# A change to a kernel

A Trainium2 kernel in Tile for eight cores. Each change is traced through the code before it is run; then its result is given, and at the end why.

## The inputs

From the reference program:

~~~python
kernel_name = 'mk_prb_d1_jaxref_r4_92c536'
~~~

The reference program's inputs, by name, type and shape, before any split over the cores:

~~~text
L0_attn_x: bfloat16 [4, 1024, 256]
L0_attn_W_qkv: bfloat16 [256, 768]
L0_attn_b_qkv: bfloat16 [768]
L0_attn_W_out: bfloat16 [256, 256]
L0_attn_b_out: bfloat16 [256]
L0_ffn_w_gate: bfloat16 [16, 256]
L0_ffn_w1_e: bfloat16 [16, 128, 256]
L0_ffn_w3_e: bfloat16 [16, 128, 256]
L0_ffn_w2_e: bfloat16 [16, 256, 128]
L0_ffn_w1_s: bfloat16 [256, 256]
L0_ffn_w3_s: bfloat16 [256, 256]
L0_ffn_w2_s: bfloat16 [256, 256]
~~~

## The kernel

This version passes the check below.

~~~python
import contextlib
import numpy as np
import ml_dtypes
import concourse.bass as bass
import concourse.tile as tile
from concourse import mybir
AF = mybir.ActivationFunctionType
OP = mybir.AluOpType
BF = mybir.dt.bfloat16
F32 = mybir.dt.float32
I32 = mybir.dt.int32
AX = mybir.AxisListType
ET = mybir.EngineType
C0 = 54.0
BMAX = 128.0
MMAX = 10.0
def input_shard_spec():
    return {"L0_attn_x": (("core_a", "core_b"), None, None)}
NCB = 128 + 4 * 128 + 8 + 64
def _tables():
    bf = ml_dtypes.bfloat16
    cb = np.zeros((128, NCB), np.float32)
    cb[:, :128] = np.eye(128)
    for gg in range(2):
        for j in range(4):
            for r in range(16):
                src = 16 * (4 * gg + j)
                cb[src + r, 128 + gg * 256 + 32 * j + r] = 1.0
                rot, sg = (r + 8, -1.0) if r < 8 else (r - 8, 1.0)
                cb[src + rot, 128 + gg * 256 + 128 + 32 * j + r] = sg
                cb[src + r, 640 + 4 * gg + j] = 1.0
                for hg in range(2):
                    g = 2 * hg + gg
                    cb[32 * j + r, 648 + g * 16 + 4 * g + j] = 1.0
    cf = np.zeros((128, 32), np.float32)
    for b in range(4):
        cf[:, 16 + 4 * b : 16 + 5 * b] = 1.0
    for v in range(4):
        cf[32 * v : 32 * v + 32, v % 2] = 1.0
        cf[32 * v : 32 * v + 32, 2 + v % 2] = -1.0
        cf[32 * v + 16, 4] = -4.0 * C0
        cf[32 * v + 16, 5] = 1.0
    inv = 1.0 / 10000.0 ** (np.arange(0, 16, 2, dtype=np.float64) / 16)
    ang = np.arange(1024)[None, :] * inv[:, None]
    cos, sin = np.cos(ang), np.sin(ang)
    tb = np.zeros((128, 2, 1024), np.float32)
    for p in range(128):
        tb[p, 0] = cos[p % 8]
        tb[p, 1] = sin[p % 8]
    return cb.astype(bf), cf, tb.astype(bf)
def kernel(tc: tile.TileContext, ins: dict, outs: list) -> None:
    nc = tc.nc
    cb_np, cf_np, tb_np = _tables()
    cb_d = nc.inline_tensor(cb_np, name="cbt")
    cf_d = nc.inline_tensor(cf_np, name="cft")
    tb_d = nc.inline_tensor(tb_np, name="ropet")
    x2 = ins["L0_attn_x"][0]
    wqkv, bqkv = ins["L0_attn_W_qkv"], ins["L0_attn_b_qkv"]
    wout, bout = ins["L0_attn_W_out"], ins["L0_attn_b_out"]
    wg = ins["L0_ffn_w_gate"]
    w1e, w3e, w2e = ins["L0_ffn_w1_e"], ins["L0_ffn_w3_e"], ins["L0_ffn_w2_e"]
    w1s, w3s, w2s = ins["L0_ffn_w1_s"], ins["L0_ffn_w3_s"], ins["L0_ffn_w2_s"]
    out = outs[0]
    with contextlib.ExitStack() as es:
        cp = es.enter_context(tc.sbuf_pool(name="const", bufs=1))
        wk = es.enter_context(tc.sbuf_pool(name="work", bufs=3))
        pp = es.enter_context(tc.psum_pool(name="ps", bufs=2))
        dp = es.enter_context(tc.tile_pool(name="dram", bufs=1, space=bass.MemoryType.DRAM))
        BUFS = {"s": 2, "g": 1, "u": 1, "a0": 1, "a1": 1}
        def ps(shape, dtype, tag, name):
            return pp.tile(shape, dtype, tag=tag, bufs=BUFS[tag], name=name)
        xt = cp.tile([128, 8, 256], BF, name="xt")
        cb = cp.tile([128, NCB], BF, name="cb")
        brow = cp.tile([6, 128], BF, name="brow")
        cf = cp.tile([128, 32], F32, name="cf")
        wn = cp.tile([128, 2, 768], BF, name="wn")
        tb = cp.tile([128, 2, 1024], BF, name="tb")
        bor = cp.tile([1, 256], BF, name="bor")
        wo = cp.tile([128, 2, 256], BF, name="wo")
        w1T = cp.tile([128, 2, 18 * 128], BF, name="w1T")
        w3T = cp.tile([128, 2, 18 * 128], BF, name="w3T")
        wx = cp.tile([128, 2, 18 * 128], BF, name="wx")
        w2T = cp.tile([128, 18, 256], BF, name="w2T")
        wgT = cp.tile([128, 2, 16], BF, name="wgT")
        xrT = cp.tile([128, 2, 512], BF, name="xrT")
        tq = cp.tile([128, 2, 512], BF, name="tq")
        xo = cp.tile([128, 4, 256], BF, name="xo")
        ones = cp.tile([128, 128], BF, name="ones")
        warm = cp.tile([128, 1], F32, name="warm")
        epst = cp.tile([128, 1], F32, name="epst")
        zb = cp.tile([128, 512], BF, name="zb")
        w1f = w1e[:, :, :].rearrange("e f h -> (e f) h")
        w3f = w3e[:, :, :].rearrange("e f h -> (e f) h")
        w2f = w2e[:, :, :].rearrange("e h f -> (e h) f")
        mv = cp.tile([128, 8, 2], F32, name="mv")
        rstd = cp.tile([128, 8], F32, name="rstd")
        nmr = cp.tile([128, 8], F32, name="nmr")
        xn = cp.tile([128, 8, 256], BF, name="xn")
        mhalf = cp.tile([128, 4], F32, name="mhalf")
        def root(b):
            sl = slice(4 * b, 4 * b + 4)
            nc.vector.tensor_scalar(out=rstd[:, sl], in0=mv[:, sl, 1], scalar1=1e-5, scalar2=None, op0=OP.add)
            nc.gpsimd.tensor_tensor(out=rstd[:, sl], in0=rstd[:, sl], in1=mhalf[:], op=OP.pow)
        def norm(b, tiles):
            sl = slice(4 * b, 4 * b + 4)
            nc.vector.scalar_tensor_tensor(out=nmr[:, sl], in0=mv[:, sl, 0], scalar=-1.0, in1=rstd[:, sl], op0=OP.mult, op1=OP.mult)
            for i in tiles:
                nc.vector.tensor_scalar(
                    out=xn[:, i, :], in0=xt[:, i, :], scalar1=rstd[:, i : i + 1], scalar2=nmr[:, i : i + 1],
                    op0=OP.mult, op1=OP.add,
                )
        def norm_act(tiles):
            for i in tiles:
                nc.scalar.activation(out=xn[:, i, :], in_=xt[:, i, :], func=AF.Identity, scale=rstd[:, i : i + 1], bias=nmr[:, i : i + 1])
        with tc.manual_schedule(engines={ET.SP, ET.Activation, ET.Pool, ET.DVE}):
            for b in range(4):
                eng = (nc.sync, nc.scalar)[b % 2]
                eng.dma_start(out=xt[:, 2 * b : 2 * b + 2, :], in_=x2[b * 256 : (b + 1) * 256, :].rearrange("(t p) c -> p t c", p=128))
            nc.gpsimd.dma_start(out=cb[:], in_=cb_d[:, :])
            nc.gpsimd.dma_start(out=brow[:], in_=bqkv[:].rearrange("(o n) -> o n", n=128))
            nc.scalar.dma_start(out=cf[:], in_=cf_d[:, :])
            nc.scalar.dma_start(out=wn[:], in_=wqkv[:, :].rearrange("(k p) n -> p k n", p=128))
            nc.scalar.dma_start(out=tb[:], in_=tb_d[:, :, :])
            nc.scalar.dma_start(out=wo[:], in_=wout[:, :].rearrange("(k p) n -> p k n", p=128))
            nc.scalar.dma_start(out=bor[:], in_=bout[:].rearrange("(o n) -> o n", o=1))
            nc.vector.memset(epst[:], 0.0)
            nc.vector.memset(mhalf[:], -0.5)
            nc.vector.memset(zb[:], 0.0)
            nc.vector.memset(ones[:], 1.0)
            nc.scalar.activation(out=warm[:], in_=epst[:], func=AF.Tanh)
            pid = nc.partition_id()
            half = pid % 2
            own = half * 512
            nc.gpsimd.dma_start(out=tq[:], in_=tb_d[:, :, bass.ds(own, 512)])
            st = cp.tile([128, 8, 6], F32, name="st")
            for i in range(8):
                nc.vector.bn_stats(out=st[:, i, :], in_=xt[:, i, :])
                if i > 0:
                    nc.vector.bn_aggr(out=mv[:, i - 1, :], in_=st[:, i - 1, :])
                if i == 4:
                    root(0)
            nc.vector.bn_aggr(out=mv[:, 7, :], in_=st[:, 7, :])
            root(1)
            nc.gpsimd.dma_start(out=xo[:], in_=x2[bass.ds(own, 512), :].rearrange("(t p) c -> p t c", p=128))
            nc.sync.dma_start_transpose(out=xrT[:], in_=x2[bass.ds(own, 512), :])
            nc.sync.dma_start_transpose(out=wgT[:], in_=wg[:, :])
            nc.sync.dma_start_transpose(out=w1T[:, :, 2048:2304], in_=w1s[:, :])
            nc.sync.dma_start_transpose(out=w3T[:, :, 2048:2304], in_=w3s[:, :])
            nc.sync.dma_start_transpose(out=w2T[:, 16:18, :], in_=w2s[:, :])
            def swap(c0, c1):
                nc.sync.dma_start(out=wx[0:64, :, c0:c1], in_=w1T[64:128, :, c0:c1])
                nc.sync.dma_start(out=wx[64:128, :, c0:c1], in_=w3T[0:64, :, c0:c1])
            for q in range(4):
                nc.sync.dma_start_transpose(out=w1T[:, :, q * 512 : (q + 1) * 512], in_=w1f[q * 512 : (q + 1) * 512, :])
                nc.sync.dma_start_transpose(out=w3T[:, :, q * 512 : (q + 1) * 512], in_=w3f[q * 512 : (q + 1) * 512, :])
                if q == 0:
                    swap(2048, 2304)
                nc.sync.dma_start_transpose(
                    out=w2T[:, q * 4 : (q + 1) * 4, :].rearrange("p e h -> p (e h)").rearrange("p (o n) -> p o n", o=1),
                    in_=w2f[q * 1024 : (q + 1) * 1024, :],
                )
                if q > 0:
                    swap(q * 512 - 512, q * 512)
            swap(1536, 2048)
        ident = cb[:, 0:128]
        bm8 = cb[:, 640:648]
        def sel(gg, s):
            return cb[:, 128 + gg * 256 + s * 128 : 256 + gg * 256 + s * 128]
        acc = [ps([128, 512], F32, f"a{r}", f"acc{r}") for r in range(2)]
        for r in range(2):
            nc.tensor.matmul(acc[r][:], lhsT=zb[64 * r : 64 * r + 64, 0:128], rhs=zb[64 * r : 64 * r + 64, :], start=True, stop=True)
        xnT = cp.tile([128, 2, 1024], BF, name="xnT")
        bcol = cp.tile([128, 8], F32, name="bcol")
        xoT = cp.tile([128, 2, 512], BF, name="xoT")
        xs = cp.tile([128, 2, 512], BF, name="xs")
        def warmup(k):
            for i in range(k):
                nc.tensor.matmul(acc[i % 2][:], lhsT=zb[:, 0:128], rhs=zb[:], start=True, stop=True)
        def tpose(b):
            for k in range(2):
                pt = ps([128, 512], BF, "gu"[k], "pt")
                for i in range(4):
                    nc.tensor.transpose(pt[:, i * 128 : (i + 1) * 128], xn[:, 4 * b + i, k * 128 : (k + 1) * 128], ident)
                if b == 1:
                    nc.vector.tensor_copy(out=xnT[:, k, b * 512 : (b + 1) * 512], in_=pt[:])
                else:
                    nc.scalar.copy(out=xnT[:, k, b * 512 : (b + 1) * 512], in_=pt[:])
        Qz = cp.tile([128, 4, 2, 512], BF, name="Qz")
        Kf = cp.tile([128, 4, 1024], BF, name="Kf")
        sq = [cp.tile([128, 1536], BF, name=f"sq{h}") for h in range(2)]
        ksum = cp.tile([128, 4, 2], F32, name="ksum")
        mq = cp.tile([16, 4], F32, name="mq")
        kqb = [cp.tile([128, 1536], BF, name=f"kqb{h}") for h in range(2)]
        kr = [cp.tile([128, 2, 1024], BF, name=f"kr{h}") for h in range(2)]
        qr = [cp.tile([128, 2, 512], BF, name=f"qr{h}") for h in range(2)]
        Qf = [cp.tile([128, 512], BF, name=f"Qf{g}") for g in range(4)]
        def kproj(hg, hf, dst):
            for k in range(2):
                nc.tensor.matmul(dst, lhsT=wn[:, k, 256 + hg * 128 : 384 + hg * 128], rhs=xnT[:, k, hf * 512 : (hf + 1) * 512], start=(k == 0), stop=(k == 1))
        def qproj(hg, dst):
            for k in range(2):
                nc.tensor.matmul(dst, lhsT=wn[:, k, hg * 128 : (hg + 1) * 128], rhs=xoT[:, k, :], start=(k == 0), stop=(k == 1))
        def kbias(hg, hf, src):
            nc.scalar.activation(out=kqb[hg][:, 512 + hf * 512 : 1024 + hf * 512], in_=src, func=AF.Identity, bias=bcol[:, 2 + hg : 3 + hg])
        def qbias(hg, cs, src):
            nc.scalar.activation(out=kqb[hg][:, cs], in_=src[:, cs], func=AF.Identity, bias=bcol[:, hg : hg + 1])
        def krope(hg, hf):
            hs = slice(hf * 512, hf * 512 + 512)
            nc.vector.tensor_tensor(out=kr[hg][:, :, hs], in0=kqb[hg][:, 512 + hf * 512 : 1024 + hf * 512].unsqueeze(1).to_broadcast([128, 2, 512]), in1=tb[:, :, hs], op=OP.mult)
        def qrope(hg, cs):
            nc.vector.tensor_tensor(out=qr[hg][:, :, cs], in0=kqb[hg][:, cs].unsqueeze(1).to_broadcast([128, 2, cs.stop - cs.start]), in1=tq[:, :, cs], op=OP.mult)
        def ksel(hg, hf, dsts):
            for s in range(2):
                for gg in range(2):
                    rs = slice(64 * gg, 64 * gg + 64)
                    nc.tensor.matmul(dsts[gg], lhsT=sel(gg, s)[rs], rhs=kr[hg][rs, s, hf * 512 : hf * 512 + 512], start=(s == 0), stop=(s == 1))
        def qsel(hg, cs, dsts):
            for s in range(2):
                for gg in range(2):
                    rs = slice(64 * gg, 64 * gg + 64)
                    nc.tensor.matmul(dsts[gg][:, cs], lhsT=sel(gg, s)[rs], rhs=qr[hg][rs, s, cs], start=(s == 0), stop=(s == 1))
        def kfin(g, hf, src):
            nc.scalar.activation(out=Kf[:, g, hf * 512 : hf * 512 + 512], in_=src, func=AF.Identity, bias=cf[:, 5:6], accum_out=ksum[:, g, hf : hf + 1])
        def qfin(g, cs, src):
            nc.vector.tensor_scalar(out=Qf[g][:, cs], in0=src[:, cs], scalar1=cf[:, 4:5], scalar2=None, op0=OP.add)
        def mask(g, cs, eng=nc.vector):
            for jj in range(2):
                eng.tensor_scalar(out=Qz[:, g, jj, cs], in0=Qf[g][:, cs], scalar1=cf[:, jj : jj + 1], scalar2=None, op0=OP.mult)
        def squares(hg):
            nc.gpsimd.tensor_tensor(out=sq[hg][:], in0=kqb[hg][:], in1=kqb[hg][:], op=OP.mult)
        def guard_a():
            pn = ps([128, 12, 16], F32, "u", "pn")
            for hg in range(2):
                for i in range(12):
                    nc.tensor.matmul(pn[:, i, hg * 8 : hg * 8 + 8], lhsT=sq[hg][:, i * 128 : (i + 1) * 128], rhs=bm8, start=True, stop=True)
            mx = cp.tile([128, 2, 16], BF, name="mx")
            nc.vector.tensor_reduce(out=mx[:, 0, :], in_=pn[:, 0:4, :].rearrange("p t h -> p h t"), axis=AX.X, op=OP.max)
            nc.vector.tensor_reduce(out=mx[:, 1, :], in_=pn[:, 4:12, :].rearrange("p t h -> p h t"), axis=AX.X, op=OP.max)
            ks2 = cp.tile([128, 4], BF, name="ks2")
            kss = cp.tile([128, 4], F32, name="kss")
            nc.vector.tensor_tensor(out=kss[:], in0=ksum[:, :, 0], in1=ksum[:, :, 1], op=OP.add)
            nc.vector.tensor_scalar(out=kss[:], in0=kss[:], scalar1=BMAX / MMAX / 1024.0, scalar2=None, op0=OP.mult)
            nc.vector.tensor_tensor(out=ks2[:], in0=kss[:], in1=kss[:], op=OP.mult)
            return mx, ks2
        def guard_b(mx, ks2):
            pnt = ps([16, 512], BF, "u", "pnt")
            for s in range(2):
                nc.tensor.transpose(pnt[:, s * 128 : s * 128 + 128], mx[:, s, :], ident)
            pkb = ps([16, 8], F32, "g", "pkb")
            for g in range(4):
                nc.tensor.matmul(pkb[:, 0:1], lhsT=cb[:, 648 + g * 16 : 664 + g * 16], rhs=ks2[:, g : g + 1], start=(g == 0), stop=(g == 3))
            nc.vector.tensor_reduce(out=mq[:, 0:2], in_=pnt[:, 0:256].rearrange("p (s n) -> p s n", s=2), axis=AX.X, op=OP.max)
            nc.vector.tensor_tensor(out=mq[:, 2:3], in0=mq[:, 1:2], in1=pkb[:, 0:1], op=OP.max)
            nc.vector.tensor_tensor(out=mq[:, 3:4], in0=mq[:, 0:1], in1=mq[:, 2:3], op=OP.mult)
            fl = cp.tile([16, 1], BF, name="fl")
            nc.vector.tensor_scalar(out=fl[:], in0=mq[:, 3:4], scalar1=(4.0 * BMAX) ** 2, scalar2=None, op0=OP.is_lt)
            return fl
        fi = cp.tile([1, 1], I32, name="fi")
        def guard_c(fl):
            pf = ps([1, 8], F32, "u", "pf")
            nc.tensor.matmul(pf[:, 0:1], lhsT=fl[:], rhs=ones[0:16, 0:1], start=True, stop=True)
            nc.vector.tensor_copy(out=fi[:], in_=pf[:, 0:1])
        def true_max():
            idf = wk.tile([128, 128], F32, name="idf", bufs=1)
            nc.vector.tensor_copy(out=idf[:], in_=ident)
            M = wk.tile([128, 4, 128], F32, name="M", bufs=1)
            nc.vector.memset(M[:], 0.0)
            Kl, Ql = Kf[:].rearrange("p g k -> p (g k)"), Qz[:].rearrange("p g j q -> p (g j q)")
            with tc.For_i(0, 4) as g:
                kg, qg = sq[0][:, 0:1024], sq[1][:, 0:1024]
                nc.vector.tensor_copy(out=kg, in_=Kl[:, bass.ds(g * 1024, 1024)])
                nc.vector.tensor_copy(out=qg, in_=Ql[:, bass.ds(g * 1024, 1024)])
                for j in range(4):
                    rs = slice(64 * (j // 2), 64 * (j // 2) + 64)
                    for qt in range(4):
                        sp = ps([128, 2, 512], F32, "s", "sp")
                        for hf in range(2):
                            nc.tensor.matmul(
                                sp[:, hf, :], lhsT=qg[rs, j % 2 * 512 + qt * 128 : j % 2 * 512 + qt * 128 + 128],
                                rhs=kg[rs, hf * 512 : hf * 512 + 512], start=True, stop=True,
                            )
                        nc.vector.tensor_reduce(out=M[:, qt, 32 * j + 16 : 32 * j + 17], in_=sp[:].rearrange("p a b -> p (a b)"), axis=AX.X, op=OP.max)
                MT = ps([128, 512], F32, "s", "MT")
                for qt in range(4):
                    nc.tensor.transpose(MT[:, qt * 128 : (qt + 1) * 128], M[:, qt, :], idf[:])
                for jj in range(2):
                    qd = Ql[:, bass.ds(g * 1024 + jj * 512, 512)]
                    nc.vector.scalar_tensor_tensor(out=qd, in0=MT[:], scalar=cf[:, 2 + jj : 3 + jj], in1=qd, op0=OP.mult, op1=OP.add)
        def again(w, n):
            Kl, Vl = Kf[:].rearrange("p g k -> p (g k)"), Va[:].rearrange("p t h d -> p (t h d)")
            for r in range(2):
                nc.tensor.matmul(acc[r][:], lhsT=zb[64 * r : 64 * r + 64, 0:128], rhs=zb[64 * r : 64 * r + 64, :], start=True, stop=True)
            with tc.For_i(0, n) as kt:
                s = ps([128, 2, 512], F32, "s", "s")
                kg = wk.tile([128, 128], BF, name="kg1", bufs=2)
                vg = wk.tile([128, 68], BF, name="vg", bufs=2)
                nc.vector.tensor_copy(out=kg[:], in_=Kl[:, bass.ds(kt * 128 + w * 1024, 128)])
                nc.vector.tensor_copy(out=vg[:], in_=Vl[:, bass.ds(kt * 272 + w * 68, 68)])
                for r in range(2):
                    rs = slice(64 * r, 64 * r + 64)
                    nc.tensor.matmul(s[:, r, :], lhsT=kg[rs, :], rhs=Qz[rs, w, :, 0:256], start=True, stop=True)
                p = kr[0][:, 0, :]
                nc.scalar.activation(out=p, in_=s[:].rearrange("p a b -> p (a b)"), func=AF.Exp, scale=0.25)
                for b in range(8):
                    o = 256 + b * 17
                    for r in range(2):
                        rs = slice(64 * r, 64 * r + 64)
                        nc.tensor.matmul(
                            acc[r][:, o : o + 17], lhsT=p[rs, b * 128 : (b + 1) * 128],
                            rhs=vg[rs, b // 2 * 17 : b // 2 * 17 + 17], start=False, stop=True, skip_group_check=True,
                        )
        cbc = [cp.tile([128, 4, 2, 16, 32], BF, name=f"cbc{c}") for c in range(2)]
        def gate():
            pg = ps([128, 128], F32, "u", "pg")
            for i in range(4):
                for k in range(2):
                    nc.tensor.matmul(pg[:, i * 16 : (i + 1) * 16], lhsT=xrT[:, k, i * 128 : (i + 1) * 128], rhs=wgT[:, k, :], start=(k == 0), stop=(k == 1))
            for k in range(2):
                nc.tensor.matmul(pg[:, 64:80], lhsT=ones[:], rhs=wgT[:, k, :], start=(k == 0), stop=(k == 1))
            yield
            V, G = nc.vector, nc.gpsimd
            pgs = cp.tile([128, 5, 16], F32, name="pgs")
            V.tensor_copy(out=pgs[:], in_=pg[:, 0:80].rearrange("p (t e) -> p t e", e=16))
            yield
            mo = cp.tile([128, 4, 2], F32, name="mo")
            nc.vector.tensor_copy(out=mo[:], in_=mv[:, bass.ds(half * 4, 4), :])
            yield
            ro = cp.tile([128, 4], F32, name="ro")
            nc.vector.tensor_copy(out=ro[:], in_=rstd[:, bass.ds(half * 4, 4)])
            yield
            lg = cp.tile([128, 4, 16], F32, name="lg")
            V.tensor_tensor(out=lg[:], in0=pgs[:, 4:5, :].to_broadcast([128, 4, 16]), in1=mo[:, :, 0:1].to_broadcast([128, 4, 16]), op=OP.mult)
            yield
            V.tensor_tensor(out=lg[:], in0=pgs[:, 0:4, :], in1=lg[:], op=OP.subtract)
            yield
            V.tensor_tensor(out=lg[:], in0=lg[:], in1=ro[:].unsqueeze(2).to_broadcast([128, 4, 16]), op=OP.mult)
            yield
            nc.scalar.activation(out=lg[:], in_=lg[:], func=AF.Tanh, scale=0.5)
            yield
            sc = cp.tile([128, 4, 4, 4], F32, name="sc")
            scf = sc[:].rearrange("p t g e -> p (t g e)")
            V.tensor_scalar(out=scf, in0=lg[:].rearrange("p t e -> p (t e)"), scalar1=0.5, scalar2=0.5, op0=OP.mult, op1=OP.add)
            yield
            s2 = scf.rearrange("p (n a b) -> p n a b", a=2, b=2)
            hi = cp.tile([128, 16, 2], F32, name="hi")
            lo = cp.tile([128, 16, 2], F32, name="lo")
            V.tensor_tensor(out=hi[:], in0=s2[:, :, :, 0], in1=s2[:, :, :, 1], op=OP.max)
            yield
            V.tensor_tensor(out=lo[:], in0=s2[:, :, :, 0], in1=s2[:, :, :, 1], op=OP.min)
            yield
            V.tensor_tensor(out=lo[:], in0=hi[:], in1=lo[:], op=OP.add)
            yield
            gs = cp.tile([128, 4, 4], F32, name="gs")
            gsf = gs[:].rearrange("p t g -> p (t g)")
            gt1 = cp.tile([128, 16], F32, name="gt1")
            V.tensor_tensor(out=gt1[:], in0=lo[:, :, 0], in1=lo[:, :, 1], op=OP.max)
            yield
            V.tensor_tensor(out=gsf, in0=hi[:, :, 0], in1=hi[:, :, 1], op=OP.add)
            yield
            V.tensor_tensor(out=gsf, in0=gsf, in1=gt1[:], op=OP.max)
            yield
            rk = cp.tile([128, 4, 4], F32, name="rk")
            gtc = cp.tile([128, 4, 4, 4], F32, name="gtc")
            eqc = cp.tile([128, 4, 4, 4], F32, name="eqc")
            ga, gb = gs[:].unsqueeze(2).to_broadcast([128, 4, 4, 4]), gs[:].unsqueeze(3).to_broadcast([128, 4, 4, 4])
            V.tensor_tensor(out=gtc[:], in0=ga, in1=gb, op=OP.is_gt)
            yield
            V.tensor_tensor(out=eqc[:], in0=ga, in1=gb, op=OP.is_equal)
            yield
            V.tensor_tensor(out=eqc[:], in0=eqc[:], in1=cf[:, 16:32].rearrange("p (b a) -> p b a", a=4).unsqueeze(1).to_broadcast([128, 4, 4, 4]), op=OP.mult)
            yield
            V.tensor_tensor(out=gtc[:], in0=gtc[:], in1=eqc[:], op=OP.add)
            yield
            V.tensor_reduce(out=rk[:], in_=gtc[:], axis=AX.X, op=OP.add)
            yield
            al = cp.tile([128, 4, 4], F32, name="al")
            V.tensor_scalar(out=al[:], in0=rk[:], scalar1=1.5, scalar2=None, op0=OP.is_lt)
            yield
            mk = cp.tile([128, 4, 16], F32, name="mk")
            V.scalar_tensor_tensor(
                out=mk[:].rearrange("p t (g e) -> p t g e", e=4), in0=sc[:], scalar=1.0,
                in1=al[:].unsqueeze(3).to_broadcast([128, 4, 4, 4]), op0=OP.add, op1=OP.mult,
            )
            yield
            m8 = cp.tile([128, 4, 8], F32, name="m8")
            rep = cp.tile([128, 4, 16], F32, name="rep")
            for i in range(4):
                V.max(out=m8[:, i, :], in_=mk[:, i, :])
                yield
            V.memset(m8[:, :, 4:8], -4.0)
            yield
            for i in range(4):
                V.match_replace(out=rep[:, i, :], in_to_replace=m8[:, i, :], in_values=mk[:, i, :], imm_value=-2.0)
                yield
            cw = cp.tile([128, 4, 16], F32, name="cw")
            V.scalar_tensor_tensor(out=cw[:], in0=rep[:], scalar=-2.0, in1=sc[:].rearrange("p t g e -> p t (g e)"), op0=OP.is_equal, op1=OP.mult)
            yield
            ws = cp.tile([128, 4], F32, name="ws")
            V.tensor_reduce(out=ws[:], in_=cw[:], axis=AX.X, op=OP.add)
            yield
            V.tensor_scalar(out=ws[:], in0=ws[:], scalar1=1e-6, scalar2=2.0, op0=OP.add, op1=OP.mult)
            yield
            V.reciprocal(out=ws[:], in_=ws[:])
            yield
            cwb = cp.tile([128, 4, 16], BF, name="cwb")
            V.tensor_tensor(out=cwb[:], in0=cw[:], in1=ws[:].unsqueeze(2).to_broadcast([128, 4, 16]), op=OP.mult)
            yield
            cT = cp.tile([128, 2, 32], BF, name="cT")
            V.transpose(out=cT[:].rearrange("p c k -> p (c k)"), in_=cwb[:].rearrange("p t e -> p (t e)"))
            yield
            cd = dp.tile([2, 128, 32], BF, name="cd")
            G.dma_start(out=cd[:].rearrange("c r k -> r c k"), in_=cT[:])
            for c in range(2):
                G.dma_start(
                    out=cbc[c][:].rearrange("p a t e k -> p (a t e k)"),
                    in_=cd[c].rearrange("r k -> (r k)").rearrange("(o n) -> o n", o=1).to_broadcast([128, 4096]),
                )
        gate_ops = gate()
        def adv(k):
            for _ in range(k):
                next(gate_ops, None)
        Va = cp.tile([128, 8, 16, 17], BF, name="Va")
        nc.gpsimd.memset(Va[:, :, :, 16:17], 1.0)
        def vproj(i, tag):
            pv_ = ps([128, 2, 256], F32, tag, "pv_")
            for a in range(2):
                for k in range(2):
                    nc.tensor.matmul(pv_[:, a, :], lhsT=xnT[:, k, (i + a) * 128 : (i + a + 1) * 128], rhs=wn[:, k, 512:768], start=(k == 0), stop=(k == 1))
            nc.vector.tensor_copy(out=Va[:, i : i + 2, :, 0:16], in_=pv_[:].rearrange("p a (h d) -> p a h d", d=16))
        xres = cp.tile([128, 4, 256], F32, name="xres")
        bvT = cp.tile([128, 2, 128], BF, name="bvT")
        def bvt():
            for k in range(2):
                nc.vector.tensor_scalar(out=bvT[:, k, :], in0=ones[:], scalar1=bcol[:, 4 + k : 5 + k], scalar2=None, op0=OP.mult)
        def residual():
            pbo = ps([128, 256], F32, "u", "pbo")
            for k in range(2):
                nc.tensor.matmul(pbo[:], lhsT=bvT[:, k, :], rhs=wo[:, k, :], start=(k == 0), stop=False)
            nc.tensor.matmul(pbo[:], lhsT=ones[0:1, :], rhs=bor[0:1, :], start=False, stop=True)
            brd = cp.tile([128, 256], F32, name="brd")
            nc.scalar.copy(out=brd[:], in_=pbo[:])
            for i in range(4):
                nc.gpsimd.tensor_tensor(out=xres[:, i, :], in0=xo[:, i, :], in1=brd[:], op=OP.add)
        def gu_mm(gp, up, e, a, ts):
            for kk in range(4):
                for r, dst in ((0, gp), (1, up)):
                    src, w = (xoT, (w1T, w3T)[r]) if kk % 2 == r else (xs, wx)
                    rs = slice(64 * r, 64 * r + 64)
                    nc.tensor.matmul(dst[:, a, :], lhsT=w[rs, kk // 2, e * 128 : (e + 1) * 128], rhs=src[rs, kk // 2, ts], start=(kk == 0), stop=(kk == 3))
        def silu_u(gp, up, out_, shape, comb):
            uc = wk.tile(shape, BF, name="uc")
            if comb is None:
                nc.vector.tensor_scalar(out=uc[:], in0=up[:], scalar1=0.5, scalar2=None, op0=OP.mult)
            else:
                nc.vector.tensor_tensor(
                    out=uc[:].rearrange("p e (a k) -> p a e k", k=32), in0=up[:].rearrange("p e (a k) -> p a e k", k=32), in1=comb, op=OP.mult
                )
            t = wk.tile(shape, BF, name="t")
            nc.scalar.activation(out=t[:], in_=gp[:], func=AF.Tanh, scale=0.5)
            gc = wk.tile(shape, BF, name="gc")
            nc.vector.tensor_tensor(out=gc[:], in0=gp[:], in1=uc[:], op=OP.mult)
            nc.vector.scalar_tensor_tensor(out=out_, in0=t[:], scalar=1.0, in1=gc[:], op0=OP.add, op1=OP.mult)
        fresh = [True, True]
        ytile = [None]
        def y_mm(h, a, ts, e):
            for r in range(2):
                rs = slice(64 * r, 64 * r + 64)
                nc.tensor.matmul(acc[r][:, 0:256], lhsT=h[rs, a, ts], rhs=w2T[rs, e, :], start=fresh[r], stop=True, skip_group_check=True)
                fresh[r] = False
        hsh = [cp.tile([128, 2, 256], BF, name=f"hsh{c}") for c in range(2)]
        class Shared:
            def __init__(self, c):
                self.c = c
            def first(self):
                self.gp = ps([128, 2, 256], F32, "g", "gps")
                self.up = ps([128, 2, 256], F32, "u", "ups")
                gu_mm(self.gp, self.up, 16, 0, slice(self.c * 256, (self.c + 1) * 256))
            def second(self):
                gu_mm(self.gp, self.up, 17, 1, slice(self.c * 256, (self.c + 1) * 256))
            def act(self):
                silu_u(self.gp, self.up, hsh[self.c][:], [128, 2, 256], None)
            def third(self):
                pass
        class Group:
            def __init__(self, n):
                self.t, self.q = n // 4, n % 4
                self.ts = slice(self.t * 128, self.t * 128 + 128)
            def first(self):
                self.gp = ps([128, 4, 128], F32, "g", "gp")
                self.up = ps([128, 4, 128], F32, "u", "up")
                for a in range(2):
                    gu_mm(self.gp, self.up, 4 * self.q + a, a, self.ts)
            def second(self):
                for a in range(2, 4):
                    gu_mm(self.gp, self.up, 4 * self.q + a, a, self.ts)
            def act(self):
                self.h = wk.tile([128, 4, 128], BF, name="h", bufs=8)
                silu_u(self.gp, self.up, self.h[:], [128, 4, 128], cbc[self.t // 2][:, :, self.t % 2, 4 * self.q : 4 * self.q + 4, :])
            def third(self):
                assert ytile[0] in (None, self.t)
                ytile[0] = self.t
                if self.q == 0:
                    for a in range(2):
                        y_mm(hsh[self.t // 2], a, slice((self.t % 2) * 128, (self.t % 2) * 128 + 128), 16 + a)
                for a in range(4):
                    y_mm(self.h, a, slice(0, 128), 4 * self.q + a)
        chunks = [(0, 2), (2, 1), (3, 1)]
        mine = [cp.tile([128, nq, 256], BF, name=f"mine{c}") for c, (_, nq) in enumerate(chunks)]
        every = [cp.tile([128, 8, nq * 256], BF, name=f"every{c}") for c, (_, nq) in enumerate(chunks)]
        on = [cp.tile([128, nq, 256], BF, name=f"on{c}") for c, (_, nq) in enumerate(chunks)]
        its = [(c, w, kt) for c, (_, nq) in enumerate(chunks) for w in range(2 * nq) for kt in range(8)]
        ptile = {}
        def scores(n):
            c, w, kt = its[n]
            q0, nq = chunks[c]
            ng = 2 // nq
            s = ps([128, 2, 512], F32, "s", "s")
            for i in range(ng):
                g = w * ng + i
                for r in range(2):
                    rs = slice(64 * r, 64 * r + 64)
                    nc.tensor.matmul(
                        s[:, r, i * 256 : i * 256 + 512 // ng], lhsT=Kf[rs, g, kt * 128 : (kt + 1) * 128],
                        rhs=Qz[rs, g, :, q0 * 128 : (q0 + nq) * 128], start=True, stop=True,
                    )
            return s
        def exps(n, s, p=None):
            p = wk.tile([128, 1024], BF, name="p", bufs=8) if p is None else p
            nc.scalar.activation(out=p[:], in_=s[:].rearrange("p a b -> p (a b)"), func=AF.Exp, scale=0.25)
            ptile[n] = p
        def pvs(n):
            c, w, kt = its[n]
            nq = chunks[c][1]
            p = ptile.pop(n)
            for b in range(8):
                if nq == 2:
                    head, slot = 4 * w + b // 2, b
                else:
                    slot = 4 * (b // 2 % 2) + 2 * (b // 4) + b % 2
                    head = 8 * w + slot
                o = 256 + slot * 17
                for r in range(2):
                    rs = slice(64 * r, 64 * r + 64)
                    nc.tensor.matmul(acc[r][:, o : o + 17], lhsT=p[rs, b * 128 : (b + 1) * 128], rhs=Va[rs, kt, head, :], start=fresh[r], stop=True, skip_group_check=True)
                    fresh[r] = False
            if kt == 7:
                evac(c, w, n == 63)
        def evac(c, w, last):
            nq = chunks[c][1]
            pa = wk.tile([128, 392], F32, name="pa", bufs=2)
            lo = 0 if ytile[0] is not None and not last else 256
            nc.vector.tensor_copy(out=pa[:, lo:], in_=acc[0][:, lo:392])
            nc.vector.tensor_tensor(out=pa[:, lo:], in0=acc[1][:, lo:392], in1=pa[:, lo:], op=OP.add)
            po_ = pa[:, 256:392].rearrange("p (j q d) -> p j q d", j=8 // nq, q=nq)
            rl = wk.tile([128, 8 // nq, nq], F32, name="rl")
            nc.vector.reciprocal(out=rl[:], in_=po_[:, :, :, 16])
            wd = 128 // nq
            for q in range(nq):
                nc.vector.tensor_tensor(
                    out=on[c][:, q, w * wd : (w + 1) * wd].rearrange("p (j d) -> p j d", d=16), in0=po_[:, :, q, 0:16],
                    in1=rl[:, :, q : q + 1].to_broadcast([128, 8 // nq, 16]), op=OP.mult,
                )
            if ytile[0] is not None and not last:
                yx = xres[:, ytile[0], :]
                nc.gpsimd.tensor_tensor(out=yx, in0=pa[:, 0:256], in1=yx, op=OP.add)
                ytile[0] = None
            fresh[:] = [True, True]
        oTs = [cp.tile([128, 2, nq, 128], BF, name=f"oT{c}") for c, (_, nq) in enumerate(chunks)]
        def out_t(c, ks, tag):
            nq = chunks[c][1]
            pt2 = ps([128, len(ks), nq, 128], BF, tag, "pt2")
            for i, k in enumerate(ks):
                for q in range(nq):
                    nc.tensor.transpose(pt2[:, i, q, :], on[c][:, q, k * 128 : (k + 1) * 128], ident)
            return pt2
        def out_c(c, ks, pt2):
            nc.vector.tensor_copy(out=oTs[c][:, ks[0] : ks[-1] + 1], in_=pt2[:])
        def out_mm(c, ks, po):
            for q in range(chunks[c][1]):
                for k in ks:
                    nc.tensor.matmul(po[:, q, :], lhsT=oTs[c][:, k, q, :], rhs=wo[:, k, :], start=(k == 0), stop=(k == 1))
        def out_add(c, po):
            q0, nq = chunks[c]
            nc.vector.tensor_tensor(out=mine[c][:], in0=po[:], in1=xres[:, q0 : q0 + nq, :], op=OP.add)
        def out_a(c):
            out_c(c, (0, 1), out_t(c, (0, 1), "u"))
        def out_b(c):
            po = ps([128, chunks[c][1], 256], F32, "u", "po")
            out_mm(c, (0, 1), po)
            out_add(c, po)
            send(c)
        def send(c):
            q0, nq = chunks[c]
            with tc.collective(replica_groups=[list(range(8))], shared_outs=[every[c][:]], sems=1) as cc:
                (recv,) = cc.sems
                inc = cc.remote_dma_broadcast_einops(every[c][:], mine[c][:].rearrange("p q f -> p (q f)"), remote_sem=recv, repeat="R p f -> S p R f")
                cc.wait_inc(recv, inc, acquire=[every[c][:]])
            ov = out[:, :, :].rearrange("b t f -> (b t) f").rearrange("(r q p) f -> p r q f", r=8, q=4)
            for q in range(nq):
                nc.sync.dma_start(out=ov[:, :, q0 + q, :], in_=every[c][:, :, q * 256 : (q + 1) * 256])
        C0s, C1s, ALL = slice(0, 256), slice(256, 512), slice(0, 512)
        with tc.manual_schedule(engines={ET.PE, ET.Activation, ET.DVE}):
            warmup(14)
            pb = ps([128, 8], BF, "s", "pb")
            nc.tensor.transpose(pb[:, 0:6], brow[:], ident[0:6, 0:6])
            nc.vector.tensor_copy(out=bcol[:, 0:6], in_=pb[:, 0:6])
            bvt()
            norm(0, range(0, 4))
            norm(1, range(4, 6))
            norm_act(range(6, 8))
            tpose(0)
            warmup(2)
            tpose(1)
            warmup(1)
            pk = ps([128, 2, 512], F32, "s", "pk")
            kproj(0, 0, pk[:, 0, :])
            kbias(0, 0, pk[:, 0, :])
            nc.vector.tensor_copy(out=xoT[:], in_=xnT[:, :, bass.ds(own, 512)])
            pq = ps([128, 512], F32, "g", "pq")
            qproj(0, pq[:])
            kproj(0, 1, pk[:, 1, :])
            qbias(0, C0s, pq)
            kbias(0, 1, pk[:, 1, :])
            krope(0, 0)
            qrope(0, C0s)
            krope(0, 1)
            qbias(0, C1s, pq)
            warmup(2)
            nc.gpsimd.dma_start(out=xs[0:64], in_=xoT[64:128])
            nc.gpsimd.dma_start(out=xs[64:128], in_=xoT[0:64])
            adv(2)
            pk0 = ps([128, 2, 512], F32, "s", "pk0")
            pqs = [ps([128, 512], F32, "gu"[gg], "pqs") for gg in range(2)]
            ksel(0, 0, [pk0[:, 0, :], acc[0][:]])
            qsel(0, C0s, pqs)
            ksel(0, 1, [pk0[:, 1, :], acc[1][:]])
            kfin(0, 0, pk0[:, 0, :])
            qfin(0, C0s, pqs[0])
            mask(0, C0s)
            kfin(0, 1, pk0[:, 1, :])
            qrope(0, C1s)
            qsel(0, C1s, pqs)
        groups = [Group(n) for n in range(16)]
        start = [14 + int(2.75 * u) for u in range(17)]
        shared_start = {0: 10, 1: start.pop(8)}
        ready = [18, 20, 23, 26, 34, 35, 37, 38, 43, 45, 47, 51, 58, 59, 60, 62]
        at = {}
        def later(n, f, ph=3):
            at.setdefault(n, []).append((f, ph))
        def ffn(gr, n):
            later(n, gr.first, 1)
            later(n + 1, gr.second, 1)
            later(n + 1, gr.act, 2)
        for c in range(2):
            ffn(Shared(c), shared_start[c])
        for m, gr in enumerate(groups):
            ffn(gr, start[m])
            later(ready[m], gr.third, 1)
            if m in (1, 7, 11):
                later(ready[m], lambda c={1: 0, 7: 1, 11: 2}[m], gr=gr: nc.gpsimd.tensor_copy(out=every[c][:, 0, 0:4], in_=gr.h[:, 0, 0:4]), 1)
        later(35, lambda: out_a(0))
        later(43, lambda: out_b(0))
        later(51, lambda: out_a(1))
        later(57, lambda: out_b(1))
        def q_rest():
            qfin(0, C1s, pqs[0])
            qfin(1, ALL, pqs[1])
            mask(1, ALL, nc.gpsimd)
            mask(0, C1s)
            squares(0)
            adv(5)
        def k1_in():
            for hf in range(2):
                kfin(1, hf, acc[hf][:])
        def v_in(i):
            vproj(i, "g")
            adv(1 if i == 0 else 3)
            vproj(i + 2, "u")
            adv(0 if i == 0 else 3)
        def k_in():
            for hf in range(2):
                t = ps([128, 512], F32, "gu"[hf], "pk")
                kproj(1, hf, t[:])
                kbias(1, hf, t[:])
                adv(4)
                krope(1, hf)
        def q_in():
            t = ps([128, 512], F32, "g", "pq")
            qproj(1, t[:])
            qbias(1, ALL, t)
            residual()
            adv(5)
            qrope(1, ALL)
            adv(4)
            squares(1)
        def k_sel(hf):
            ts = [ps([128, 512], F32, "gu"[gg], "pks") for gg in range(2)]
            ksel(1, hf, [t[:] for t in ts])
            for gg in range(2):
                kfin(2 + gg, hf, ts[gg][:])
            adv(8)
        def q_sel():
            ts = [ps([128, 512], F32, "gu"[gg], "pqs") for gg in range(2)]
            qsel(1, ALL, ts)
            for gg in range(2):
                qfin(2 + gg, ALL, ts[gg])
                adv(2)
            mask(3, ALL, nc.gpsimd)
            mask(2, ALL)
            adv(2)
        later(0, k1_in, 1)
        later(0, q_rest)
        later(1, lambda: v_in(0))
        later(2, lambda: v_in(4))
        later(5, lambda: adv(100))
        later(3, k_in)
        later(4, q_in)
        later(6, lambda: k_sel(0))
        later(7, lambda: k_sel(1))
        later(8, q_sel)
        gd = []
        later(12, lambda: gd.append(guard_a()))
        later(13, lambda: gd.append(guard_b(*gd[0])))
        later(13, lambda: guard_c(gd[1]))
        def filler(k):
            for i in range(k):
                for r in range(2):
                    rs = slice(64 * r, 64 * r + 64)
                    nc.tensor.matmul(acc[r][:, 392:512], lhsT=zb[rs, 0:128], rhs=zb[rs, 0:120], start=False, stop=True, skip_group_check=True)
        for n in range(2, 14):
            later(n, lambda: filler(6), 0)
        def step(n, sn):
            fs = at.get(n, [])
            end, late = n > 0 and n % 8 == 0, n % 8 < 3 and n > 2
            if end:
                if n == 64:
                    out_c(2, (0,), out_t(2, (0,), "g"))
                    po2.append(ps([128, 1, 256], F32, "u", "po"))
                    out_mm(2, (0,), po2[0])
                pvs(n - 1)
            if n + 1 < 64 and sn is None:
                sn = scores(n + 1)
            for ph in range(4):
                for f, k in fs:
                    if k == ph:
                        f()
                if ph == 0 and n >= 1 and not late:
                    while len(ptile) > 1 + (n < 4):
                        pvs(min(ptile))
                if ph == 1 and n + 1 < 64:
                    exps(n + 1, sn)
            if late and n % 8 == 2:
                while len(ptile) > 2:
                    pvs(min(ptile))
        def fallback(w):
            keep = dict(ptile)
            assert sorted(keep) == [w - 2, w - 1]
            good = nc.values_load(fi[0:1, 0:1], engines=[ET.PE, ET.Activation, ET.DVE, ET.Pool, ET.SP], min_val=0, max_val=16)
            with tc.If(good < 16, preferred_fallthrough_block=False):
                true_max()
                again(0, 8)
                evac(0, 0, False)
                again(1, w - 10)
                for n in (w - 2, w - 1):
                    exps(n, scores(n), keep[n])
                fresh[:] = [False, False]
            ptile.update(keep)
        W = 15
        po2 = []
        with tc.manual_schedule(engines={ET.PE, ET.Activation, ET.DVE}):
            exps(0, scores(0))
            for n in range(W):
                step(n, None)
        fallback(W + 1)
        with tc.manual_schedule(engines={ET.PE, ET.Activation}):
            for n in range(W, 65):
                step(n, None)
            pt2 = out_t(2, (1,), "g")
            yx = xres[:, 3, :]
            nc.vector.tensor_tensor(out=yx, in0=acc[0][:, 0:256], in1=yx, op=OP.add)
            out_c(2, (1,), pt2)
            nc.vector.tensor_tensor(out=yx, in0=acc[1][:, 0:256], in1=yx, op=OP.add)
            out_mm(2, (1,), po2[0])
            out_add(2, po2[0])
            send(2)
~~~

## The check

Each version is built for the chip and then run in the instruction-level simulator with its race detector on. The run must end, and the outputs must be finite and agree with the reference within bounds. A version can fail by a data race, a semaphore race, a deadlock, NaN or inf, wrong values, a read of memory that it has not written, or a refusal by the build. The simulator fills memory that was never written with NaN and refuses most reads of bytes that still belong to an earlier tile. Tile gives a tile its slot at its first write; tiles of one tag take their slots in the order in which the code first writes them, while other ready work may be reordered; a deadlock over slots is found when the kernel is built. The race detector takes semaphore waits and drains, with what follows from them, as order. Queue order serves between TensorE's matmuls and transposes, except in the row-tile case below; on another engine it does not order a compute instruction's write after an earlier compute instruction's read, whatever the distance. It also counts as data races, when nothing orders them, two engines on one PSUM bank and 32-partition quadrant, reads included; two matmuls from different row tiles of one tiling mode into one bank and quadrant; and two Pool instructions in which different Q7 cores both read or both write the same 16 partitions, the cores being counted from each operand's start partition. A wait on an engine's compute instruction covers its earlier compute instructions. Most reads of SBUF or PSUM bytes last written under another tensor's name are refused, padding included.

## Change 1, to the kernel above

~~~diff
--- before.py
+++ after.py
@@ -457,8 +457,10 @@
                 )
             t = wk.tile(shape, BF, name="t")
             nc.scalar.activation(out=t[:], in_=gp[:], func=AF.Tanh, scale=0.5)
+            gb = wk.tile(shape, BF, name="gb")
+            nc.vector.tensor_copy(out=gb[:], in_=gp[:])
             gc = wk.tile(shape, BF, name="gc")
-            nc.vector.tensor_tensor(out=gc[:], in0=gp[:], in1=uc[:], op=OP.mult)
+            nc.vector.tensor_tensor(out=gc[:], in0=gb[:], in1=uc[:], op=OP.mult)
             nc.vector.scalar_tensor_tensor(out=out_, in0=t[:], scalar=1.0, in1=gc[:], op0=OP.add, op1=OP.mult)
         fresh = [True, True]
         ytile = [None]
@@ -494,7 +496,7 @@
                 for a in range(2, 4):
                     gu_mm(self.gp, self.up, 4 * self.q + a, a, self.ts)
             def act(self):
-                self.h = wk.tile([128, 4, 128], BF, name="h", bufs=8)
+                self.h = wk.tile([128, 4, 128], BF, name="h", bufs=6)
                 silu_u(self.gp, self.up, self.h[:], [128, 4, 128], cbc[self.t // 2][:, :, self.t % 2, 4 * self.q : 4 * self.q + 4, :])
             def third(self):
                 assert ytile[0] in (None, self.t)
@@ -525,7 +527,7 @@
                     )
             return s
         def exps(n, s, p=None):
-            p = wk.tile([128, 1024], BF, name="p", bufs=8) if p is None else p
+            p = wk.tile([128, 1024], BF, name="p", bufs=6) if p is None else p
             nc.scalar.activation(out=p[:], in_=s[:].rearrange("p a b -> p (a b)"), func=AF.Exp, scale=0.25)
             ptile[n] = p
         def pvs(n):
@@ -624,11 +626,20 @@
             krope(0, 0)
             qrope(0, C0s)
             krope(0, 1)
+            pk1 = ps([128, 2, 512], F32, "s", "pk1")
+            kproj(1, 0, pk1[:, 0, :])
+            kproj(1, 1, pk1[:, 1, :])
+            pq1 = ps([128, 512], F32, "u", "pq1")
+            qproj(1, pq1[:])
+            kbias(1, 0, pk1[:, 0, :])
+            kbias(1, 1, pk1[:, 1, :])
             qbias(0, C1s, pq)
-            warmup(2)
+            qbias(1, ALL, pq1)
             nc.gpsimd.dma_start(out=xs[0:64], in_=xoT[64:128])
             nc.gpsimd.dma_start(out=xs[64:128], in_=xoT[0:64])
             adv(2)
+            squares(0)
+            squares(1)
             pk0 = ps([128, 2, 512], F32, "s", "pk0")
             pqs = [ps([128, 512], F32, "gu"[gg], "pqs") for gg in range(2)]
             ksel(0, 0, [pk0[:, 0, :], acc[0][:]])
@@ -641,9 +652,9 @@
             qrope(0, C1s)
             qsel(0, C1s, pqs)
         groups = [Group(n) for n in range(16)]
-        start = [14 + int(2.75 * u) for u in range(17)]
-        shared_start = {0: 10, 1: start.pop(8)}
-        ready = [18, 20, 23, 26, 34, 35, 37, 38, 43, 45, 47, 51, 58, 59, 60, 62]
+        start = [14 + 3 * m - (m > 2) for m in range(16)]
+        shared_start = {0: 8, 1: 11}
+        ready = [18, 21, 26, 27, 34, 35, 36, 39, 42, 45, 50, 51, 58, 59, 60, 63]
         at = {}
         def later(n, f, ph=3):
             at.setdefault(n, []).append((f, ph))
@@ -658,8 +669,8 @@
             later(ready[m], gr.third, 1)
             if m in (1, 7, 11):
                 later(ready[m], lambda c={1: 0, 7: 1, 11: 2}[m], gr=gr: nc.gpsimd.tensor_copy(out=every[c][:, 0, 0:4], in_=gr.h[:, 0, 0:4]), 1)
-        later(35, lambda: out_a(0))
-        later(43, lambda: out_b(0))
+        later(36, lambda: out_a(0))
+        later(42, lambda: out_b(0))
         later(51, lambda: out_a(1))
         later(57, lambda: out_b(1))
         def q_rest():
@@ -667,32 +678,19 @@
             qfin(1, ALL, pqs[1])
             mask(1, ALL, nc.gpsimd)
             mask(0, C1s)
-            squares(0)
             adv(5)
+            krope(1, 0)
+            adv(1)
+            krope(1, 1)
+            qrope(1, ALL)
         def k1_in():
             for hf in range(2):
                 kfin(1, hf, acc[hf][:])
         def v_in(i):
             vproj(i, "g")
-            adv(1 if i == 0 else 3)
+            adv(4)
             vproj(i + 2, "u")
-            adv(0 if i == 0 else 3)
-        def k_in():
-            for hf in range(2):
-                t = ps([128, 512], F32, "gu"[hf], "pk")
-                kproj(1, hf, t[:])
-                kbias(1, hf, t[:])
-                adv(4)
-                krope(1, hf)
-        def q_in():
-            t = ps([128, 512], F32, "g", "pq")
-            qproj(1, t[:])
-            qbias(1, ALL, t)
-            residual()
-            adv(5)
-            qrope(1, ALL)
             adv(4)
-            squares(1)
         def k_sel(hf):
             ts = [ps([128, 512], F32, "gu"[gg], "pks") for gg in range(2)]
             ksel(1, hf, [t[:] for t in ts])
@@ -712,16 +710,15 @@
         later(0, q_rest)
         later(1, lambda: v_in(0))
         later(2, lambda: v_in(4))
-        later(5, lambda: adv(100))
-        later(3, k_in)
-        later(4, q_in)
-        later(6, lambda: k_sel(0))
-        later(7, lambda: k_sel(1))
-        later(8, q_sel)
+        later(3, lambda: adv(100))
+        later(3, lambda: k_sel(0))
+        later(4, lambda: k_sel(1))
+        later(5, q_sel)
         gd = []
-        later(12, lambda: gd.append(guard_a()))
-        later(13, lambda: gd.append(guard_b(*gd[0])))
-        later(13, lambda: guard_c(gd[1]))
+        later(6, lambda: gd.append(guard_a()))
+        later(7, lambda: gd.append(guard_b(*gd[0])))
+        later(8, lambda: guard_c(gd[1]), 0)
+        later(10, residual)
         def filler(k):
             for i in range(k):
                 for r in range(2):
~~~

### Trace

1. The diff by hunk.
- `silu_u`: new SBUF tile `gb` (pool `wk`, 3 slots, bf16). `gp` is copied into it, and `gc` now multiplies `gb` by `uc`.
- `h`: 8 slots become 6.
- `p`: 8 slots become 6.
- Prologue: `pk1` (tag "s") and `pq1` (tag "u"); K and Q projections and biases of head group 1; `warmup(2)` removed; both `squares` moved here.
- `start`, `shared_start`, `ready`: new tables.
- `out_a(0)` 35 to 36, `out_b(0)` 43 to 42.
- `q_rest` takes the ropes of group 1; `k_in` and `q_in` are removed; the `adv` counts change.
- `adv(100)`, `k_sel`, `q_sel` and the guards move earlier; `residual` moves to step 10.

2. `gb`. Is the operand legal? `nc.vector.tensor_copy(out=gb[:], in_=gp[:])` has one PSUM input and an SBUF output. The later `tensor_tensor` has two SBUF inputs, both starting at partition 0, so the quadrant hang that the Trainium skill describes for VectorE does not apply. ScalarE's Tanh and this copy both read the bank of `gp`. The skill's PSUM page counts even two reads as a collision, but Tile serializes two engines on one bank of a tensor, and the old multiply already read `gp` there. The extra bf16 rounding precedes a product that was bf16 already, so it is small. The `ga, gb` in `gate` are Python locals and share no tile.

3. Space. `gb` adds 3 x 1024 = 3072 B per partition; `p` gives back 2 x 2048 and `h` 2 x 1024. The net is 3072 B less. PSUM stays at 4+1+1+1+1 = 8 banks.

4. Six `p` slots: how many are live? At n=7 phase 0 drains to {7}, then `exps(8)` gives {7,8}. At n=8 `pvs(7)` leaves {8}, then {8,9}. n=9 gives three; n=10 gives {8,9,10,11} and then drains to two. The peak is 4. `exps(n+1)` reuses the slot of n-5, already popped. After step 14 the dict is {14,15}, so `assert sorted(keep) == [w - 2, w - 1]` holds with w=16.

5. Six `h` slots. `start` = 14,17,20,22,25,28,31,34,37,40,43,46,49,52,55,58, with `act` one step later. Group m needs `third` of m-6 to be earlier: m=6 writes at 32 against 18; m=10 at 44 against 34; m=12 at 50 against 36; m=15 at 59 against 45. Each `third` follows its own `act`: 18 after 15, 26 after 21, 39 after 35, 63 after 59. The Pool copies at 21, 39 and 51 read `h` of m=1, 7, 11, whose slots return at m=7 (35), 13 (53) and none. No cycle forms.

6. The y windows. `evac` runs at steps 24, 32, 40, 48, 56 and 64, and resets `ytile`. Token tile 0 uses 18, 21 | 26, 27; tile 1 uses 34, 35, 36, 39; tile 2 uses 42, 45 | 50, 51; tile 3 uses 58, 59, 60, 63. No window mixes two tiles, so `assert ytile[0] in (None, self.t)` holds. Could a second start flag clear the other group's bits? At 42 and 50 the third now precedes the deferred `pvs`. The shared list `fresh` gives start=True only to the first matmul per bank after an evacuation; later columns find clear bits and overwrite, which is the idiom the skill's PSUM page allows.

7. Outputs. Chunk 0 has iterations 0 to 31, evacuated by step 32, so `out_a(0)` at 36 has all of `on[0]`. `out_b(0)` at 42 needs `xres` 0 and 1, whose last addition is in the evacuation of 40. `out_b(1)` at 57 follows the evacuation of 56.

8. Tags "g" and "u" hold one slot each. Is any tile still open when the next is written? Groups hold them from start phase 1 to start+1 phase 2. `out_a(0)` at 36 phase 3 lies between act 35 and start 37; `out_b(0)` at 42 between 41 and 43; 51 between 50 and 52; 57 between 56 and 58. Early on: `v_in` 1 and 2, `k_sel` 3 and 4, `q_sel` 5, `pn` 6, `pnt`/`pkb` 7, `pf` at 8 phase 0, `Shared(0)` 8 phase 1 to 9, `pbo` 10, `Shared(1)` 11 to 12, group 0 from 14. Every holder is consumed in program order before the next. Group 0 stays open across `fallback`, which allocates PSUM under "s" only.

9. Prologue slots. Tag "s" goes `pb`, `pk`, `pk1`, `pk0`. `pk1` needs the `bcol` copy; `pk0` needs `kbias(0, 1)`; both are written earlier. "u" goes `pt`, `pq1`, `pg`, `pqs[1]`; `qbias(1, ALL, pq1)` precedes `adv(2)`, and the second `adv` step copies `pg` out before `qsel`. `ALL` is assigned just above this block.

10. Moved readers. `qproj(1)` reads `xoT` after its copy; `kproj(1, 1)` reads `xnT` after `tpose(1)`; `bcol` is filled first. All 1536 columns of each `kqb` are written before `squares`. The removed `warmup(2)` only wrote `acc`, and `ksel` restarts those banks. `krope(1)` and `qrope(1)` at step 0 precede `k_sel(0)` at 3.

11. Guard and gate. `guard_a` at 6 needs `ksum` for all four groups: `k_sel` at 3 and 4 closes that. `gd[0]` and `gd[1]` exist before `guard_c` at 8. `adv(100)` at 3 exhausts the generator, so `cbc` is written before group 0's `act` at 15. `true_max` and `again` overwrite `sq` and `kr[0]`, whose normal readers end by step 6.

12. Row tiles. `ksel` in `k_sel` writes "g" from rows 0-63 and "u" from rows 64-127, with engine reads between uses. `filler` keeps acc[r] on row tile r, and `k1_in` has read `acc` before step 2. No pair is left unordered.

13. `Shared(1)` moves from 36 to 11 and may stall for weights. The SP transposes and swaps that feed it depend on no compute, so this costs time only. `hsh[1]` is a constant tile and lasts until 42.

14. Forecast: nothing found fails. The riskiest access is the reuse of `h` with 6 slots, closed by the `ready` values in step 5; next are the single-slot "g"/"u" hand-overs of step 8. A pass is expected.

Verdict before the run: it passes the check (chance of passing: 84 in 100).

### Result

The version passed the check.

## Why change 1 passed

A near version deadlocked:

~~~text
concourse.bass_interp.DeadlockException: Deadlock detected!
Tile pf_1064 (needed by I-1065, InstMatmult from kernel.py::261) is waiting for a slot of tag 'u' of pool 'ps' (bufs=1); all of that tag's slots are held by up_1045.
If the tiles on a line above must be live at the same time, raise bufs= for their tag or give some of them another tag.
Core 0, ins I-1066, InstTensorCopy from kernel.py::262 deadlocked waiting for instruction I-1065, InstMatmult from kernel.py::261 to complete in instruction I-1066
Core 0, ins I-1068, InstMatmult from kernel.py::524 deadlocked waiting for instruction I-1065, InstMatmult from kernel.py::261 to start in instruction I-1068
[cut]
~~~

From that version to this one:

~~~diff
--- before.py
+++ after.py
@@ -639,4 +639,6 @@
             nc.gpsimd.dma_start(out=xs[64:128], in_=xoT[0:64])
             adv(2)
+            squares(0)
+            squares(1)
             pk0 = ps([128, 2, 512], F32, "s", "pk0")
             pqs = [ps([128, 512], F32, "gu"[gg], "pqs") for gg in range(2)]
@@ -651,6 +653,6 @@
             qsel(0, C1s, pqs)
         groups = [Group(n) for n in range(16)]
-        start = [13 + 3 * m for m in range(16)]
-        shared_start = {0: 7, 1: 10}
+        start = [14 + 3 * m - (m > 2) for m in range(16)]
+        shared_start = {0: 8, 1: 11}
         ready = [18, 21, 26, 27, 34, 35, 36, 39, 42, 45, 50, 51, 58, 59, 60, 63]
         at = {}
@@ -677,6 +679,4 @@
             mask(1, ALL, nc.gpsimd)
             mask(0, C1s)
-            squares(0)
-            squares(1)
             adv(5)
             krope(1, 0)
@@ -712,12 +712,12 @@
         later(2, lambda: v_in(4))
         later(3, lambda: adv(100))
-        later(4, lambda: k_sel(0))
-        later(5, lambda: k_sel(1))
-        later(6, q_sel)
-        later(9, residual)
+        later(3, lambda: k_sel(0))
+        later(4, lambda: k_sel(1))
+        later(5, q_sel)
         gd = []
-        later(9, lambda: gd.append(guard_a()))
-        later(12, lambda: gd.append(guard_b(*gd[0])))
-        later(13, lambda: guard_c(gd[1]))
+        later(6, lambda: gd.append(guard_a()))
+        later(7, lambda: gd.append(guard_b(*gd[0])))
+        later(8, lambda: guard_c(gd[1]), 0)
+        later(10, residual)
         def filler(k):
             for i in range(k):
~~~

Tag "u" of `ps` has one slot. Both `guard_c`, through `pf = ps([1, 8], F32, "u", "pf")`, and every `first` take it. A `first` keeps it until `act` in the next step, so another "u" tile must be written before `first` or after that `act`.

The near version had `start = [13 + 3 * m for m in range(16)]` and `later(13, lambda: guard_c(gd[1]))`. That call has the default phase 3. At step 13, `Group(0).first` wrote `up` in phase 1; then `pf` needed the slot, while the readers that free `up` come in step 14 and wait for the matmuls of `second`, which stand behind `pf`'s matmul on TensorE. The message names this pair: `pf_1064` waits for "u", held by `up_1045`. The name `up` belongs to `Group`; `Shared` names its tile `ups`.

Here `later(8, lambda: guard_c(gd[1]), 0)` runs in phase 0, ahead of `Shared(0).first` in phase 1 of the same step; `pnt` was read in step 7. `residual` at 10 falls between `Shared(0).act` at 9 and `Shared(1).first` at 11. Group 0 starts at 14, after all guard work. With the default phase, `guard_c` at 8 would meet `ups` likewise (not run). The deciding rule, slots held until their readers finish and checked at build, comes from the message and the stated check.

On a chip. No chip run of this version is shown, and a pass in the simulator leaves that open.

The trace in hindsight. Step 8 decided it: it lists "`pf` at 8 phase 0, `Shared(0)` 8 phase 1 to 9" and the other "u" tiles, except the last `po` at step 64 and those of the prologue, which step 9 takes. The near version broke the hand-over between `pf` and an FFN tile, there `Group(0)`'s `up`. Step 14 placed that second, behind the `h` slots, whose counts in step 5 recount correctly.

Two statements are false. Step 6 has `evac` run at 24, 32, 40, 48, 56 and 64 and reset `ytile`. It also runs at 8 and 16, where `ytile` is still None, and at 64 `last` is true, so `ytile` is not reset there; no window mixes two tiles all the same. Step 13: "`hsh[1]` is a constant tile and lasts until 42". `third` reads `hsh[self.t // 2]` for each `q == 0`, so group 12 (t=3) reads it too, at `ready[12]` = 58. Being a bufs=1 tile written once, it suffers nothing from this.

The pass settles the six-slot `h` and `p` rings and the moved ropes for the simulator only. No step rested on left-out lines.

To carry over. When users of a one-slot PSUM tag are rescheduled, list every holder by step and phase, and check that each earlier holder's last reader is issued before the next tile's first write, especially where two holders share a step.
